# A change to a kernel

A Trainium2 kernel in raw Bass. Each change is traced through the code before it is run; then its result is given, and at the end why.

## The inputs

The reference program's inputs, by name, type and shape:

~~~text
L0_attn_y_all: float32 [4, 2048, 256]
L0_attn_Wq: float32 [64, 256]
L0_attn_bq: float32 [64]
L0_attn_Wk: float32 [64, 256]
L0_attn_bk: float32 [64]
L0_attn_Wv: float32 [64, 256]
L0_attn_bv: float32 [64]
L0_attn_Wo: float32 [256, 64]
L0_attn_bo: float32 [256]
L0_ffn_weight: float32 [256, 256]
L0_ffn_bias: float32 [256]
L1_attn_W_Q: float32 [256, 256]
L1_attn_W_K: float32 [256, 256]
L1_attn_W_V: float32 [256, 256]
L1_attn_W_O: float32 [256, 256]
L1_ffn_W_r: float32 [256, 256]
L1_ffn_W_k: float32 [256, 256]
L1_ffn_W_v: float32 [256, 256]
L1_ffn_mu_r: float32 [256]
L1_ffn_mu_k: float32 [256]
~~~

## The kernel

This version passes the check below. Parts that the changes do not touch are left out, as marked.

~~~python
from contextlib import ExitStack
import numpy as np
import concourse.bass as bass
from concourse import mybir
ALU = mybir.AluOpType
ACT = mybir.ActivationFunctionType
AX = mybir.AxisListType
F32 = mybir.dt.float32
F16 = mybir.dt.float16
BF16 = mybir.dt.bfloat16
I32 = mybir.dt.int32
FP8 = mybir.dt.float8e4
P = 128
B, T, D = 4, 2048, 256
NT = T // P
CH = 512
NQ = T // CH
TPC = CH // P
DC = D // P
EPS = 1e-5
NEG = -1e38
HALF = 64
DK0 = 64
H, DK1 = 16, 16
HG = 4
NHG = H // HG
VW = DK1 + 1
STORED = ((0, 0, 1), (0, 1, 0))
PARTS = 2
PROWS = len(STORED[0]) * DK1
LIFT = 4.0
PSTEPS = 4
UNIT1 = 32768.0
REST = 2 * DK1
MAXROWS = 2
RROWS = REST + MAXROWS
KRING, QRING = 6, 4
STEPS = [(q, kbs) for q in range(NQ) for kbs in [*[(kb,) for kb in range(TPC * q + 1)],
                                                 (TPC * q + 1, TPC * q + 3), (TPC * q + 2,)]]
STEP_AT = {(q, kb): n for n, (q, kbs) in enumerate(STEPS) for kb in kbs}
NSTEP = len(STEPS)
PAIRS0 = [(q, kp) for q in range(NQ) for kp in range(TPC * (q + 1) // 2)]
PAIR_AT = {s: n for n, s in enumerate(PAIRS0)}
CHUNKS = [(b, q) for b in range(B) for q in range(NQ)]
def span(q, kb):
    return max(0, kb - TPC * q) * P
def width(i, c):
    return CH if c < i // TPC else (i % TPC + 1) * P
def chunk_no(b, q):
    return NQ * b + q
def before(b, q, back=1):
    n = chunk_no(b, q) - back
    return CHUNKS[n] if n >= 0 else None
def lane(b, q):
    return q % 2 if b == 0 else 0
def shared(b, q):
    if b == 0:
        return before(b, q, 2) if q >= 2 else None
    return (0, NQ - 2) if (b, q) == (1, 0) else before(b, q)
def parts_slot(b, bl):
    return bl if b == 0 else bl % 2
def parts_before(b, q, bl):
    if b == 0:
        return (0, q - 1, bl) if q else None
    if bl >= 2:
        return (b, q, bl - 2)
    pb, pq = before(b, q)
    return (pb, pq, bl if pb == 0 else bl + 2)
def block_no(b, hg, q):
    return NHG * NQ * b + NQ * hg + q
def block_before(b, hg, q, back):
    n = block_no(b, hg, q) - back
    if n < 0:
        return None
    bb, rest = divmod(n, NHG * NQ)
    return (bb, *divmod(rest, NQ))
def step_no(b, hg, k):
    return (b * NHG + hg) * NSTEP + k
def step_before(b, hg, k, back):
    n = step_no(b, hg, k) - back
    if n < 0:
        return None
    g, kk = divmod(n, NSTEP)
    return (g // NHG, g % NHG, kk)
def first_step(q):
    return STEP_AT[q, 0]
def final_step(q):
    return STEP_AT[q, TPC * q + 2]
def score_jobs(k):
    q, kbs = STEPS[k]
    if kbs[0] == TPC * q + 2:
        half = CH - span(q, kbs[0])
        return [[(pair, kbs[0], half * pair, half) for pair in range(HG // 2)]]
    jobs = []
    for pair in range(HG // 2):
        pieces, at = [], 0
        for kb in kbs:
# ... lines 98 to 101 left out
def scored_with(b, hg, c):
    return [("scores", (b, hg, k, j)) for k in sorted({STEP_AT[NQ - 1, kb] for kb in range(TPC * c, TPC * (c + 1))})
            for j in range(len(score_jobs(k)))]
def scored_for(b, hg, q):
    return [("scores", (b, hg, k, j)) for k in range(STEP_AT[q, TPC * q], final_step(q) + 1)
            for j in range(len(score_jobs(k)))]
def max_units(b, hg, q):
    return [(b, hg, i, c, g) for i in range(TPC * q, TPC * (q + 1)) for c in range(q + 1) for g in range(HG // 2)
            if c < q or i % TPC in (0, 3) or (i % TPC == 1 and g == 0)]
def max_pieces(i, c, g):
    if c == i // TPC and i % TPC == 0:
        return [(g, i, 0, P), (g, i + 2, P, 3 * P)]
    if c == i // TPC and i % TPC == 1:
        return [(pair, i, 2 * P * pair, 2 * P) for pair in range(HG // 2)]
    return [(g, i, 0, width(i, c))]
BATCH = 600.0
UNIT = BATCH / 40
LEAD = 85.0
PACE0, AHEAD0 = 150.0, 50.0
PACE1, AHEAD1 = 150.0, -110.0
HOP = 0.25
SWITCH = {("F", "R"): 0.31, ("F", "C"): 0.31, ("R", "F"): 0.15, ("R", "C"): 0.15, ("C", "F"): 0.14, ("C", "R"): 0.14,
          ("F", "H"): 0.31, ("R", "H"): 0.15, ("C", "H"): 0.14, ("H", "C"): 0.14, ("H", "F"): 0.14, ("H", "R"): 0.14}
STICK = 100.0
PATIENCE = 0.25
STRETCH, WAYS, MOVE = 25.0, 16, 10.0
HOMES = {"D": (0, 2, 4), "E": (0, 1, 2, 3, 4, 5, 6), "P": (6, 5, 4, 3, 2, 1, 0), "O": (6,), "V": (7,)}
FAR_M, FAR_S = 2, 2
scored, paired = [], []
class State:
    def __init__(self, left, listed, jobs):
        self.left = left
        self.ready = {e: [] for e in ("PE", "DVE", "ACT", "POOL", "SP")}
        for name in listed:
            if not left[name]:
                self.ready[jobs[name][0]].append(name)
        self.ready_at = dict.fromkeys(listed, 0.0)
        self.free_at = dict.fromkeys(self.ready, 0.0)
        self.order = {e: [] for e in self.ready}
        self.vacant = [0.0] * 8
        self.home, self.tenants, self.start = {}, {}, {}
        self.now, self.mode, self.todo, self.work = 0.0, None, len(listed), 0.0
    def copy(self):
        new = State({}, (), {})
        new.now, new.mode, new.todo, new.work = self.now, self.mode, self.todo, self.work
        new.left, new.ready_at, new.free_at = dict(self.left), dict(self.ready_at), dict(self.free_at)
        new.home, new.start, new.vacant = dict(self.home), dict(self.start), list(self.vacant)
        new.ready = {e: list(names) for e, names in self.ready.items()}
        new.order = {e: list(names) for e, names in self.order.items()}
        new.tenants = {n: list(names) for n, names in self.tenants.items()}
        return new
class Order:
    def __init__(self):
        self.jobs = {}
        self.listed = []
    def add(self, eng, kind, item, key, time, *after, lat=0.0, claim=None, free=None, mode=None):
        name = (kind, item)
        assert name not in self.jobs, name
        self.jobs[name] = (eng, key, time, lat, [a for a in after if a is not None and a[1] is not None],
                           claim, free, mode)
        self.listed.append(name)
    def run(self):
        jobs = self.jobs
        for name, (_, _, _, _, after, _, free, _) in jobs.items():
# ... lines 166 to 192 left out
    def weights(self, at, way):
        kinds = sorted({name[0] for name in self.listed if self.jobs[name][0] == "PE"})
        if way == 0:
            return {}
        by = np.random.RandomState(WAYS * at + way).uniform(-MOVE, MOVE, len(kinds))
        return dict(zip(kinds, by))
# ... lines 199 to 202 left out
        now, mode, todo = state.now, state.mode, state.todo
        def possible(name):
            at, claim = ready_at[name], jobs[name][5]
            if claim == "D":
                return max(at, min(max(vacant[n], vacant[n + 1]) for n in HOMES[claim]))
            return max(at, sorted(vacant[n] for n in HOMES[claim])[claim == "E"]) if claim else at
# ... lines 209 to 275 left out
        state.now, state.mode, state.todo = now, mode, todo
def chunk_jobs(o, b, q):
    at = [BATCH * (b - 1) + PACE0 * q + AHEAD0]
    def key(step=1.0):
        at[0] += step
        return at[0]
    c = (b, q)
    p, p2, same = before(b, q), before(b, q, 2), shared(b, q)
    add = o.add
    def norm(ln, *after):
        add("DVE", "stats", (ln, *c), key(), 1.75, *after, ("norm", same and (ln, *same)), ("root", same and (ln, *same)))
        add("POOL", "root", (ln, *c), key(), 1.33, ("stats", (ln, *c)), ("norm", same and (ln, *same)))
        old = (2, *same) if ln == 0 and same else (ln - 1, *c) if ln else None
        add("DVE", "norm", (ln, *c), key(), 1.3, ("root", (ln, *c)),
            ("turn", old))
    def turn(ln, *after):
        add("PE", "turn", (ln, *c), key(), 0.87, ("norm", (ln, *c)), lat=0.1, claim="D", mode="F")
        add("ACT", "turned", (ln, *c), key(), 1.05, ("turn", (ln, *c)), *after, free=("turn", (ln, *c)))
    def both(ln):
        return (("turned", (ln, *c)),)
# ... lines 296 to 330 left out
        old = divmod(n - 2, len(PAIRS0)) if n >= 2 else None
        old = old and (old[0], *PAIRS0[old[1]])
# ... lines 333 to 358 left out
    norm(2, ("addf", (*c, 0)), ("addf", (*c, 1)))
    add("SP", "store x2", c, key(), 0.1, ("addf", (*c, 0)), ("addf", (*c, 1)), lat=3.0)
    turn(2, ("QK0", c), ("V0", c))
    for t in range(TPC):
        n = TPC * chunk_no(b, q) + t - 2
        old = (*CHUNKS[n // TPC], n % TPC) if n >= 0 else None
# ... lines 365 to 368 left out
    for bl in range(4):
        there = parts_before(b, q, bl)
        add("PE", "RT", (*c, bl), key(), 0.43, ("RT", p and (*p, bl)), *[("roped", (*c, t)) for t in range(TPC)], ("put", there), lat=0.1,
            claim="P", mode="F")
        add("ACT", "hi", (*c, bl), key(0.3), 0.49, ("RT", (*c, bl)), ("put", there))
        add("DVE", "res", (*c, bl), key(0.3), 0.61, ("hi", (*c, bl)), free=("RT", (*c, bl)))
        add("SP", "put", (*c, bl), key(0.9), 0.5, ("res", (*c, bl)), lat=4.0)
    for n in range(2):
        add("PE", "V1", (*c, n), key(), 1.71, *both(2), lat=0.1, claim="P", mode="F")
        add("ACT", "v1", (*c, n), key(), 0.5, ("V1", (*c, n)), ("put v", p), free=("V1", (*c, n)))
    add("SP", "put v", c, key(), 0.4, ("v1", (*c, 0)), ("v1", (*c, 1)), lat=4.0)
def head_jobs(o, b, hg):
    add = o.add
    for q in range(NQ):
        pos = BATCH * b + UNIT * (10 * hg + q * (q + 1) // 2)
        me = (b, hg, q)
        slot = block_before(b, hg, q, KRING)
        add("SP", "load k", me, pos - LEAD - 25, 0.15, ("put", (b, q, 2 * (hg // 2) + 1)),
            *(scored_with(*slot) if slot else []), lat=4.5)
        slot = block_before(b, hg, q, QRING)
        add("SP", "load q", me, pos - LEAD - 25, 0.15, ("put", (b, q, 2 * (hg // 2))),
            *(scored_for(*slot) if slot else []), lat=4.5)
        slot = block_before(b, hg, q, 2 * NQ)
        add("SP", "load v", me, pos - 25, 0.1, ("put v", (b, q)),
            *([("values", n[:3]) for _, n in scored_with(*slot) if n[3] == 0] if slot else []), lat=4.0)
        old = block_before(b, hg, q, 1)
        units = max_units(b, hg, q)
        for n, unit in enumerate(units):
# ... lines 397 to 402 left out
            far = paired[-1 - FAR_M] if len(paired) > FAR_M else None
            add("PE", "max", unit, key, 0.215 * size + (0.09 * len(pieces) if c == q else 0), ("load q", me),
                ("load k", (b, hg, c)), ("max d", far and (*far, 1)), lat=0.1, claim="E", mode="R")
            for odd in range(2):
                add("DVE", "max d", (*unit, odd), key, 0.07 * reads + 0.533 * size, ("max", unit),
                    ("nmax", block_before(b, hg, q, 2)), free=(("max", unit), odd))
        end = pos - LEAD + UNIT * (q + 1)
        add("DVE", "nmax", me, end, 0.8, *[("max d", (*unit, odd)) for unit in units for odd in range(2)], ("turnmax", old))
        add("PE", "turnmax", me, end - 20, 0.07, ("nmax", me), lat=0.1, claim="P", mode="C")
        add("DVE", "turnmax d", me, end - 20, 0.13, ("turnmax", me), ("rows", block_before(b, hg, q, 2)),
            free=("turnmax", me))
        add("SP", "rows", me, end - 20, 0.3, ("turnmax d", me), lat=2.6)
        for k in range(first_step(q), final_step(q) + 1):
            kbs = STEPS[k][1]
            key = pos + UNIT * kbs[0] / TPC
            diagonal = kbs[0] >= TPC * q
            two = step_before(b, hg, k, PSTEPS)
            exps = []
            for j, pieces in enumerate(score_jobs(k)):
                size = sum(cols for *_, cols in pieces) / CH
                scored.append((b, hg, k, j))
                far = scored[-1 - FAR_S] if len(scored) > FAR_S else None
                add("PE", "scores", (b, hg, k, j), key + j, 0.215 * size + (0.09 * len(pieces) if diagonal else 0),
                    ("rows", me), *[("load k", (b, hg, c)) for c in sorted({kb // TPC for kb in kbs})],
                    ("exp", far and (*far, 1)), lat=0.1, claim="E", mode="R")
                for odd in range(2):
                    exps.append(("exp", (b, hg, k, j, odd)))
                    add("ACT", *exps[-1], key + j + odd / 2, 0.05 + 0.427 * size,
                        ("scores", (b, hg, k, j)), ("values", two), lat=0.1, free=(("scores", (b, hg, k, j)), odd))
            size = sum(CH - span(q, kb) for kb in kbs) / CH
            add("PE", "values", (b, hg, k), key + 5, 0.84 * size, *exps,
                ("load v", (b, hg, kbs[0] // TPC)), ("values", (b, hg, k - 1) if kbs[0] else None), lat=0.1,
                claim="V" if kbs[0] == 0 else None, mode="C")
        end = pos + UNIT * (q + 1)
        add("ACT", "copy out", me, end - 20, 0.49, ("values", (b, hg, final_step(q))),
            ("turnout", block_before(b, hg, q, 2)), free=("values", (b, hg, first_step(q))))
        add("PE", "turnout", me, end + 2, 0.43, ("copy out", me), lat=0.1, claim="P", mode="F")
        add("DVE", "out", me, end + 2, 0.63, ("turnout", me), ("put att", block_before(b, hg, q, 2)),
            free=("turnout", me))
        add("SP", "put att", me, end + 2, 0.1, ("out", me), lat=3.0)
def tail_jobs(o, b, q):
    at = [BATCH * (b + 1) + PACE1 * q + AHEAD1]
    def key(step=1.0):
        at[0] += step
        return at[0]
    c = (b, q)
    p, p2 = before(b, q), before(b, q, 2)
    add = o.add
    lent = (0, NQ - 1) if c == (0, 0) else None
    add("SP", "load x2", c, key(), 0.1, ("store x2", c), ("store y", p2),
        *[("put", (0, NQ - 1, bl)) for bl in (2, 3) if c in ((0, 0), (0, 1))], lat=4.0)
    add("SP", "load att", c, key(), 0.1, *[("put att", (b, hg, q)) for hg in range(NHG)],
        ("turn", p and ("A", *p)), lat=4.0)
    def turn(ln, source, *after):
        add("PE", "turn", (ln, *c), key(), 0.87, source, lat=0.1, claim="D", mode="F")
        add("ACT", "turned", (ln, *c), key(), 1.05, ("turn", (ln, *c)), *after, free=("turn", (ln, *c)))
    def both(ln):
        return (("turned", (ln, *c)),)
    turn("A", ("load att", c), *[("V", p and (*p, n)) for n in range(2)],
         *[("QK1", lent and (*lent, t)) for t in range(TPC)], *[("V1", lent and (*lent, n)) for n in range(2)])
    for n in range(2):
        add("PE", "WO1", (*c, n), key(), 1.71, *both("A"), lat=0.1, claim="P", mode="F")
        add("DVE", "add1", (*c, n), key(), 0.62, ("WO1", (*c, n)), ("load x2", c), free=("WO1", (*c, n)))
    add("DVE", "stats", (3, *c), key(), 1.75, ("add1", (*c, 0)), ("add1", (*c, 1)), ("norm", p and (3, *p)),
        ("root", p and (3, *p)))
    add("POOL", "root", (3, *c), key(), 1.33, ("stats", (3, *c)), ("norm", p and (3, *p)))
    add("DVE", "norm", (3, *c), key(), 1.3, ("root", (3, *c)), ("turn", p and (3, *p)), ("turn", lent and (2, *lent)))
    add("POOL", "carry", c, key(), 0.2, *[("mix", p and (*p, i)) for i in range(2)],
        *[("prod", p and (*p, i)) for i in range(2)])
    turn(3, ("norm", (3, *c)), ("carry", c))
    for i in (1, 0):
        add("ACT", "prod", (*c, i), key(), 1.2, *both(3), ("carry", c),
            *[(("R", "K")[i], p and (*p, n)) for n in range(2)], *[("RT", lent and (*lent, bl)) for bl in range(4)])
        add("DVE", "mix", (*c, i), key(), 1.33, ("prod", (*c, i)), *both(3))
    for n in range(2):
        add("PE", "K", (*c, n), key(), 1.71, ("mix", (*c, 1)), lat=0.1, claim="P", mode="F")
        add("ACT", "relu", (*c, n), key(), 0.5, ("K", (*c, n)), *[("WO1", (*c, m)) for m in range(2)],
            free=("K", (*c, n)))
        add("POOL", "sq", (*c, n), key(), 1.04, ("relu", (*c, n)))
    for n in range(2):
        add("PE", "R", (*c, n), key(), 1.71, ("mix", (*c, 0)), lat=0.1, claim="P", mode="F")
        add("ACT", "gate", (*c, n), key(), 0.5, ("R", (*c, n)), ("addv", p and (*p, n)),
            lent and (("FFN", lent) if n else ("scores0", (*lent, TPC * NQ // 2 - 1))), free=("R", (*c, n)))
    for n in range(2):
        add("PE", "V", (*c, n), key(), 1.71, ("sq", (*c, 0)), ("sq", (*c, 1)), lat=0.1, claim="P", mode="F")
        add("DVE", "gated", (*c, n), key(), 0.6, ("V", (*c, n)), ("gate", (*c, n)), free=("V", (*c, n)))
        add("POOL", "addv", (*c, n), key(), 1.24, ("gated", (*c, n)))
    add("SP", "store y", c, key(), 0.1, ("addv", (*c, 0)), ("addv", (*c, 1)), lat=3.0)
def schedule():
    o = Order()
    for b, q in CHUNKS:
        chunk_jobs(o, b, q)
    for b in range(B):
        for hg in range(NHG):
            head_jobs(o, b, hg)
    for b, q in CHUNKS:
        tail_jobs(o, b, q)
    return o, o.run()
PLAN, ORDER = schedule()
COUNT, _seen = {}, {}
for _eng in ("PE", "DVE", "ACT", "POOL", "SP"):
    for _kind, _item in ORDER[_eng]:
        _seen[_kind] = _seen.get(_kind, 0) + 1
        COUNT[_kind, _item] = _seen[_kind]
KINDS = [k for k in _seen if k not in ("load x", "store x2", "put", "put v", "load k", "load q", "load v", "rows",
                                       "rows0", "put att", "load att", "load x2", "store y")]
FREED_BY = {"turn": "turned", "V0": "v0", "max0": "max0 d", "turnmax0": "turnmax0 d", "wtotal": "wbase", "scores0": "exp0", "FFN": "ffn",
            "QK1": "rope", "RT": "res", "V1": "v1", "max": "max d", "turnmax": "turnmax d", "scores": "exp",
            "turnout": "out", "WO1": "add1", "R": "gate", "K": "relu", "V": "gated"}
TENANT_BEFORE = {}
# ... lines 513 to 515 left out
REPEAT, FILL, LEAST, FIRST = 0.23, 0.8, 0.7, 14
def repeats():
    out, done, mode = {}, 0.0, None
# ... lines 519 to 531 left out
        mode = md
    return out
VACATED = {n: {} for n in range(8)}
# ... lines 535 to 540 left out
REPEATS = repeats()
def freed(name, n):
    kind, item = name
# ... lines 544 to 555 left out
    def __init__(self, eng, sems):
        self.eng, self.sems, self.made = eng, sems, {}
    def wait_ge(self, sem, count):
        if self.made.get(sem, 0) < count:
            self.made[sem] = count
            self.eng.wait_ge(self.sems[sem], count)
    def job(self, kind, item):
        if item is not None:
            self.wait_ge(kind, COUNT[kind, item])
def build(nc, x_in, y_out, w):
    ctx = ExitStack()
    with ctx:
        def sb(name, shape, dt):
            return ctx.enter_context(nc.sbuf_tensor(name, shape, dt))
        psum = ctx.enter_context(nc.psum_tensor("psum", [P, 8 * CH], F32))
        def bank(n, lo=0, hi=CH, rows=P, row=0):
            return psum[row:row + rows, n * CH + lo:n * CH + hi]
        def home(kind, item):
            return bank(PLAN.home[kind, item][0])
        def two_banks(kind, item):
            n = PLAN.home[kind, item][0]
            return psum[:, n * CH:(n + 2) * CH].rearrange("p (h n) -> p h n", h=2)
        def tiles(ap, size):
            return ap.rearrange("p (t v) -> p t v", v=size)
# ... lines 580 to 584 left out
        ones0 = sb("ones0", [P, P], BF16)
        cos = sb("cos", [P, NT, DK1], F32)
        sin = sb("sin", [P, NT, DK1], F32)
        wqk0 = sb("wqk0", [P, DC, 2 * DK0], F32)
        bqk0 = sb("bqk0", [P, 2], F32)
# ... lines 590 to 620 left out
        rec0 = sb("rec0", [P, TPC], F32)
        mx0 = sb("mx0", [P, 2, TPC, NQ], F32)
        nmax0 = sb("nmax0", [P, 2, TPC], F32)
        nmaxb0 = sb("nmaxb0", [P, 2, MAXROWS, TPC], BF16)
        nmaxT0 = sb("nmaxT0", [MAXROWS * TPC, 2, P], BF16)
        tmp16 = sb("tmp16", [P, 2, 2 * D], F16)
        rcos = sb("rcos", [P, 2, 2 * D], F32)
        roped = sb("roped", [P, TPC, 2 * D], F32)
        parts = sb("parts", [P, 2, PARTS, CH], F16)
        wnorm = sb("wnorm", [P, 4, 2], F32)
        vst = sb("vst", [P, TPC, H, VW], F32)
        kst = sb("kst", [P, KRING, HG // 2, CH], F16)
        qst = sb("qst", [P, QRING, HG // 2, CH], F16)
        vs = sb("vs", [P, 2, NT, HG * VW], F32)
        probs = sb("probs", [P, PSTEPS * HG, CH], F32)
        osb = sb("osb", [P, 2, CH], F32)
        ast = sb("ast", [P, 2, TPC, HG * DK1], F32)
        mx1 = sb("mx1", [P, 2, HG, TPC, NQ], F32)
        nmax1 = sb("nmax1", [P, 2, HG // 2, TPC], F32)
        nmaxb = sb("nmaxb", [P, MAXROWS, 2, HG // 2, TPC], F16)
        nmaxT1 = sb("nmaxT1", [HG * MAXROWS * TPC, 2, P], F16)
        rec = sb("rec", [P, TPC, HG], F32)
        xp = sb("xp", [P, 2, TPC, D], F32)
        attc = sb("attc", [P, TPC, D], F32)
        xn3 = sb("xn3", [P, TPC, D], F32)
        attT = sb("attT", [P, DC, CH], F32)
        x3T = sb("x3T", [P, DC, 1 + CH], F32)
        xrk = sb("xrk", [P, 2, DC, CH], F32)
        gate = sb("gate", [P, 2, 2 * D], F32)
        kact = attT
        lent_parts = xp[:, :, :, :].rearrange("p s t d -> p (s t d)").bitcast(F16)[:, 0:2 * PARTS * CH]
        lent_parts = lent_parts.rearrange("p (r n c) -> p r n c", r=2, n=PARTS)
        def split(b, bl):
            slot = parts_slot(b, bl)
            return parts[:, slot, :, :] if slot < 2 else lent_parts[:, slot - 2, :, :]
        xns, xnTs, qds = (xn, xn3), (xnT, attT), (qd, gate[:, 0, :])
        xqTs = (xqT, gate[:, 1, 0:CH // 2].bitcast(FP8).rearrange("p (c n) -> p c n", c=DC))
        wsquares, wones = xrk[:, 0, :, :], xrk[:, 1, 0, 0:P]
        ropeds = (roped, xrk[:, :, :, :].rearrange("p i c n -> p (i c) n"))
        x2_dram = nc.dram_tensor("x2_dram", [B, T, D], F32, kind="Internal").ap()
        att_dram = nc.dram_tensor("att_dram", [B, T, D], F32, kind="Internal").ap()
        qk_dram = nc.dram_tensor("qk_dram", [B, 2, H, len(STORED[0]), DK1, T], F16, kind="Internal").ap()
        v_dram = nc.dram_tensor("v_dram", [B, NHG, P, NT, HG * VW], F32, kind="Internal").ap()
        names = KINDS + ["weights", "weights f", "weights b", "weights r", "weights q", "weights later", "ones", "const", "ready", "ready later", "chain d", "chain p",
                         "chain s", "spread", "apart"]
        names += [f"load x {i}" for i in range(2)] + [f"store x2 {i}" for i in range(2)]
        names += [f"put {i}" for i in range(4)] + ["put v", "rows0", "load att"]
        names += [f"load k {i}" for i in range(KRING)] + [f"load q {i}" for i in range(QRING)]
        names += [f"rows {i}" for i in range(QRING)] + [f"load v {i} {c}" for i in range(2) for c in range(NQ)]
        names += [f"put att {i}" for i in range(2)]
        names += [f"load x2 {i}" for i in range(2)] + [f"store y {i}" for i in range(2)]
        S = {name: ctx.enter_context(nc.semaphore("s_" + name.replace(" ", "_"))) for name in names}
        W0, W1 = 16 * 8, 16 * 5
        NIDENT, NCONST = 13, 26
        def x_loaded(wt, b, q):
            wt.wait_ge(f"load x {q % 2}", 16 * (chunk_no(b, q) // 2 + 1))
        def x2_stored(wt, b, q):
            wt.wait_ge(f"store x2 {q % 2}", 16 * (chunk_no(b, q) // 2 + 1))
        def y_stored(wt, b, q):
            wt.wait_ge(f"store y {q % 2}", 16 * (chunk_no(b, q) // 2 + 1))
        def x2_loaded(wt, b, q):
            wt.wait_ge(f"load x2 {q % 2}", 16 * (chunk_no(b, q) // 2 + 1))
        def parts_put(wt, b, q, bl):
            wt.wait_ge(f"put {bl}", 16 * len(STORED[0]) * (chunk_no(b, q) + 1))
        def v_put(wt, b, q):
            wt.wait_ge("put v", 16 * NHG * (chunk_no(b, q) + 1))
        def rows0_written(wt, b, q):
            wt.wait_ge("rows0", 32 * (chunk_no(b, q) + 1))
        def k_loaded(wt, b, hg, c):
            n = block_no(b, hg, c)
            wt.wait_ge(f"load k {n % KRING}", 32 * (n // KRING + 1))
        def q_loaded(wt, b, hg, q):
            n = block_no(b, hg, q)
            wt.wait_ge(f"load q {n % QRING}", 32 * (n // QRING + 1))
        def rows_written(wt, b, hg, q):
            n = block_no(b, hg, q)
            wt.wait_ge(f"rows {n % QRING}", 64 * (n // QRING + 1))
        def v_loaded(wt, b, hg, c):
            wt.wait_ge(f"load v {hg % 2} {c}", 16 * ((NHG * b + hg) // 2 + 1))
        def att_put(wt, b, hg, q):
            n = block_no(b, hg, q)
            wt.wait_ge(f"put att {n % 2}", 16 * (n // 2 + 1))
        def att_loaded(wt, b, q):
            wt.wait_ge("load att", 16 * (chunk_no(b, q) + 1))
        def moments(ln, b, q):
            return ln + 4 * lane(b, q) if ln < 3 else 3
        def turned(wt, ln, b, q):
            wt.job("turned", (ln, b, q))
        block = ctx.enter_context(nc.Block())
        @block.sync
        def _(sp):
            wt = Waits(sp, S)
            def cw(a):
                return a.rearrange("(c p) n -> p c n", p=P)
            raw = roped[:, 0, :].rearrange("p (c d) -> p c d", c=DC)
            def load_x(b, q):
                sp.dma_start(xs[:, q % 2, :, :], x_in[b, CH * q:CH * (q + 1), :].rearrange(
                    "(t p) d -> p t d", p=P)).then_inc(S[f"load x {q % 2}"], 16)
            load_x(0, 0)
            for dst, src in [
                (wqk0[:, :, :], cw(w["wqk0"])), (bqk0[0:DK0, :], w["bqk0"]), (bqk0[DK0:P, :], w["bqk0"]),
                (wv0[:, :, :], cw(w["wv0"])),
            ]:
                sp.dma_start(dst, src).then_inc(S["weights"], 16)
            sp.dma_start(raw, cw(w["wf"])).then_inc(S["weights f"], 16)
            load_x(0, 1)
            for rows in (slice(0, DK0), slice(DK0, P)):
                sp.dma_start(wo0[rows, 0:D], w["wo0"]).then_inc(S["weights"], 16)
            sp.dma_start(bf[:, :], w["bf"].rearrange("(a d) -> a d", a=1).broadcast_to([P, D])
                         ).then_inc(S["weights b"], 16)
            for kind, item in ORDER["SP"]:
# ... lines 732 to 738 left out
                elif kind == "store x2":
                    b, q = item
                    wt.job("addf", (b, q, 0))
                    wt.job("addf", (b, q, 1))
                    sp.dma_start(x2_dram[b, CH * q:CH * (q + 1), :].rearrange("(t p) d -> p t d", p=P),
                                 xs[:, q % 2, :, :]).then_inc(S[f"store x2 {q % 2}"], 16)
                elif kind == "rows0":
# ... lines 746 to 749 left out
                    for row in (REST, HALF + REST):
                        sp.dma_start(nm0[row:row + MAXROWS, at, :], nmaxT0[:, at, :]).then_inc(S["rows0"], 16)
                    if item == (0, 0):
                        for dst, src in [(cos, w["cos"]), (sin, w["sin"])]:
                            sp.dma_start(dst[:, :, :], src.rearrange("(t p) d -> p t d", p=P)
                                         ).then_inc(S["weights r"], 16)
                    elif item == (0, NQ - 1):
                        for dst, src in [(wo1, w["wo1"]), (wr, w["wr"]), (wk, w["wk"]), (wv, w["wv"])]:
                            sp.dma_start(dst[:, :, :], cw(src)).then_inc(S["weights later"], 16)
                        sp.dma_start(mu[:, :, :], w["mu"]).then_inc(S["weights later"], 16)
                elif kind == "put":
                    b, q, bl = item
                    half, side = divmod(bl, 2)
                    wt.job("res", item)
                    for n, part in enumerate(STORED[side]):
                        rows = qk_dram[b, side, 8 * half:8 * (half + 1), n, :, CH * q:CH * (q + 1)]
                        sp.dma_start(rows, split(b, bl)[:, part, :]).then_inc(S[f"put {bl}"], 16)
                elif kind == "put v":
                    b, q = item
                    wt.job("v1", (b, q, 0))
                    wt.job("v1", (b, q, 1))
                    for hg in range(NHG):
                        sp.dma_start(v_dram[b, hg, :, TPC * q:TPC * (q + 1), :],
                                     vst[:, :, HG * hg:HG * (hg + 1), :].rearrange("p t h v -> p t (h v)")
                                     ).then_inc(S["put v"], 16)
                elif kind in ("load k", "load q"):
                    b, hg, c = item
# ... lines 777 to 780 left out
                    if side:
                        slot, into = n % KRING, kst
                        old = block_before(b, hg, c, KRING)
                        users = scored_with(*old) if old else []
                    else:
                        slot, into = n % QRING, qst
                        old = block_before(b, hg, c, QRING)
                        users = scored_for(*old) if old else []
# ... lines 789 to 792 left out
                    for odd in range(2):
                        heads = slice(HG * hg + odd, HG * (hg + 1), 2)
                        of = qk_dram[b, side, heads, :, :, cols].rearrange("g n d t -> n d g t")
                        sp.dma_start(into[HALF * odd:HALF * odd + PROWS, slot, :, :],
                                     of.rearrange("n d g t -> (n d) g t")).then_inc(loaded, 16)
                elif kind == "load v":
                    b, hg, c = item
                    v_put(wt, b, c)
                    old = block_before(b, hg, c, 2 * NQ)
                    for _, user in scored_with(*old) if old else []:
                        wt.job("values", user[:3])
                    sp.dma_start(vs[:, hg % 2, TPC * c:TPC * (c + 1), :],
                                 v_dram[b, hg, :, TPC * c:TPC * (c + 1), :]).then_inc(S[f"load v {hg % 2} {c}"], 16)
                elif kind == "rows":
                    n = block_no(*item)
                    wt.job("turnmax d", item)
                    for odd in range(2):
                        for row in range(MAXROWS):
                            at = 8 * (2 * row + odd)
                            sp.dma_start(qst[HALF * odd + PROWS + row:HALF * odd + PROWS + row + 1, n % QRING, :, :],
                                         nmaxT1[at:at + 8, n % 2, :]).then_inc(S[f"rows {n % QRING}"], 16)
                elif kind == "put att":
                    b, hg, q = item
                    n = block_no(*item)
                    wt.job("out", item)
                    sp.dma_start(att_dram[b, CH * q:CH * (q + 1), HG * DK1 * hg:HG * DK1 * (hg + 1)].rearrange(
                        "(t p) v -> p t v", p=P), ast[:, n % 2, :, :]).then_inc(S[f"put att {n % 2}"], 16)
                elif kind == "load att":
                    b, q = item
                    for hg in range(NHG):
                        att_put(wt, b, hg, q)
                    old = before(b, q)
                    if old:
                        wt.job("turn", ("A", *old))
                    sp.dma_start(attc[:, :, :], att_dram[b, CH * q:CH * (q + 1), :].rearrange(
                        "(t p) d -> p t d", p=P)).then_inc(S["load att"], 16)
                elif kind == "load x2":
                    b, q = item
                    if (b, q) in ((0, 0), (0, 1)):
                        for bl in (2, 3):
                            parts_put(wt, 0, NQ - 1, bl)
                    x2_stored(wt, b, q)
                    old = before(b, q, 2)
                    if old:
                        y_stored(wt, *old)
                    sp.dma_start(xp[:, q % 2, :, :], x2_dram[b, CH * q:CH * (q + 1), :].rearrange(
                        "(t p) d -> p t d", p=P)).then_inc(S[f"load x2 {q % 2}"], 16)
                elif kind == "store y":
                    b, q = item
                    wt.job("addv", (b, q, 0))
                    wt.job("addv", (b, q, 1))
                    sp.dma_start(y_out[b, CH * q:CH * (q + 1), :].rearrange("(t p) d -> p t d", p=P),
                                 xp[:, q % 2, :, :]).then_inc(S[f"store y {q % 2}"], 16)
                else:
                    raise AssertionError(kind)
            y_stored(wt, B - 1, NQ - 2)
            y_stored(wt, B - 1, NQ - 1)
        @block.gpsimd
        def _(pool):
            wt = Waits(pool, S)
            done = S["const"]
            fresh = [(ident[:, :], 0.0), (identh[:, :, :], 0.0), (maskk[:, :, :], 0.0), (maskq[:, :, :], 0.0),
                     (ones0[:, :], 0.0), (mhalf[:, :], -0.5), (nm0[:, :, :], 0.0), (bvcol[:, :], 1.0),
                     (vst[:, :, :, DK1:VW], 1.0), (wo0[:, D:D + 1], 1.0)]
            n = 0
            for rows, value in fresh:
# ... lines 859 to 989 left out
        def _(act):
            wt = Waits(act, S)
            def cw(a):
                return a.rearrange("(c p) n -> p c n", p=P)
            for dst, src in [(bv0[:, :], w["bv0"].rearrange("(d a) -> d a", a=1)),
                             (boc[:, :], w["bo0"].rearrange("(a d) -> a d", a=1).broadcast_to([P, D]))]:
                act.dma_start(dst, src).then_inc(S["weights"], 16)
            for dst, src in [
                (wqk1[:, :, :], cw(w["wqk1"])), (wv1[:, :, :], cw(w["wv1"])),
            ]:
                act.dma_start(dst, src).then_inc(S["weights q"], 16)
            for kind, item in ORDER["ACT"]:
                if kind == "turned":
# ... lines 1003 to 1085 left out
                elif kind == "v1":
# ... lines 1087 to 1091 left out
                    act.activation(vst[:, 2 * n:2 * n + 2, :, 0:DK1].rearrange("p t h d -> p (t h) d"),
                                   tiles(home("V1", item), DK1), ACT.Copy).then_inc(S["v1"], 1)
                elif kind == "exp":
                    b, hg, k, j, odd = item
# ... lines 1096 to 1102 left out
                    else:
                        half = pieces[0][3]
                        dst = probs[:, at + odd:at + HG:2, 0:half]
                        src = src.rearrange("p (g n) -> p g n", n=half)
                    act.activation(dst, src, ACT.Exp, scale=DK1 ** -0.5 / LIFT ** 2).then_inc(S["exp"], 1)
                elif kind == "copy out":
                    b, hg, q = item
# ... lines 1110 to 1147 left out
        def _(dve):
            wt = Waits(dve, S)
            links = [0]
            def link(ins):
                links[0] += 1
                ins.then_inc(S["chain d"], 1)
                wt.wait_ge("chain d", links[0])
# ... lines 1155 to 1172 left out
            def later_weights():
                wt.wait_ge("weights later", W1)
                dve.tensor_scalar(wv[:, :, :], wv[:, :, :], 0.5, None, ALU.mult).then_inc(S["ready later"], 1)
                dve.tensor_scalar(omu[:, :, :], mu[:, :, :], -1.0, 1.0, ALU.mult, ALU.add
                                  ).then_inc(S["ready later"], 1)
            for kind, item in ORDER["DVE"]:
# ... lines 1179 to 1301 left out
                elif kind == "rope":
# ... lines 1303 to 1310 left out
                    wt.job("QK1", item)
                    half = DK1 // 2
                    src = home("QK1", item).rearrange("p (h d) -> p h d", d=DK1)
                    to_cos = rcos[:, t % 2, :].rearrange("p (h d) -> p h d", d=DK1)
                    to_sin = ropeds[lane(b, q)][:, t, :].rearrange("p (h d) -> p h d", d=DK1)
                    cs = cos[:, TPC * q + t, :].unsqueeze(1)
                    sn = sin[:, TPC * q + t, :].unsqueeze(1)
                    dve.tensor_tensor(to_cos, src, cs.broadcast_to([P, 2 * H, DK1]), ALU.mult)
                    dve.tensor_tensor(to_sin[:, :, 0:half], src[:, :, half:DK1],
                                      sn[:, :, 0:half].broadcast_to([P, 2 * H, half]), ALU.mult)
                    dve.tensor_tensor(to_sin[:, :, half:DK1], src[:, :, 0:half],
                                      sn[:, :, half:DK1].broadcast_to([P, 2 * H, half]), ALU.mult
                                      ).then_inc(S["rope"], 1)
                elif kind == "res":
# ... lines 1325 to 1328 left out
                elif kind == "max d":
# ... lines 1330 to 1333 left out
                    pieces = max_pieces(i, c, g)
                    src = PLAN.home["max", item[:5]][odd]
                    if pieces[0][0] == pieces[-1][0]:
                        for _, tile, at, cols in pieces:
                            ins = dve.tensor_reduce(mx1[:, n % 2, 2 * g + odd, tile % TPC, c:c + 1],
                                                    bank(src, at, at + cols), AX.X, ALU.max)
                    else:
                        cols = pieces[0][3]
                        ins = dve.tensor_reduce(mx1[:, n % 2, odd:HG:2, i % TPC, c],
                                                tiles(bank(src, 0, cols * len(pieces)), cols), AX.X, ALU.max)
                    ins.then_inc(S["max d"], 1)
                elif kind == "nmax":
# ... lines 1346 to 1351 left out
                    for odd in range(2):
                        ins = dve.tensor_reduce(nmax1[:, odd, :, :], mx1[:, n % 2, odd:HG:2, :, 0:q + 1], AX.X, ALU.max,
                                                negate=True)
                    link(ins)
                    link(dve.tensor_scalar(nmaxb[:, 0, :, :, :], nmax1[:, :, :, :], 1.0 / UNIT1, None, ALU.mult))
                    ins = dve.scalar_tensor_tensor(out=nmaxb[:, 1, :, :, :].rearrange("p o g t -> p (o g t)"),
                                                   in0=nmax1[:, :, :, :].rearrange("p o g t -> p (o g t)"), scalar=1.0 / UNIT1,
                                                   in1=nmaxb[:, 0, :, :, :].rearrange("p o g t -> p (o g t)"),
                                                   op0=ALU.mult, op1=ALU.subtract)
                    ins.then_inc(S["nmax"], 1)
                elif kind == "turnmax d":
                    b, hg, q = item
                    n = block_no(*item)
                    old = block_before(b, hg, q, 2)
                    if old:
                        rows_written(wt, *old)
                    wt.job("turnmax", item)
                    dve.tensor_copy(nmaxT1[:, n % 2, :], home("turnmax", item).bitcast(F16)[0:32, 0:P]
                                    ).then_inc(S["turnmax d"], 1)
                elif kind == "out":
                    b, hg, q = item
                    n = block_no(*item)
                    old = block_before(b, hg, q, 2)
                    if old:
                        att_put(wt, *old)
                    wt.job("turnout", item)
                    wt.job("out", block_before(b, hg, q, 1))
                    ps = home("turnout", item).rearrange("p (t h v) -> p t h v", t=TPC, h=HG)
                    link(dve.reciprocal(rec[:, :, :], ps[:, :, :, DK1]))
                    dve.tensor_tensor(ast[:, n % 2, :, :].rearrange("p t (h v) -> p t h v", h=HG),
                                      ps[:, :, :, 0:DK1], rec[:, :, :].unsqueeze(3).broadcast_to([P, TPC, HG, DK1]),
                                      ALU.mult).then_inc(S["out"], 1)
                elif kind == "add1":
                    b, q, n = item
                    x2_loaded(wt, b, q)
                    wt.job("WO1", item)
                    x = xp[:, q % 2, 2 * n:2 * n + 2, :].rearrange("p t d -> p (t d)")
                    dve.tensor_tensor(x, home("WO1", item), x, ALU.add).then_inc(S["add1"], 1)
                elif kind == "mix":
                    b, q, i = item
                    turned(wt, 3, b, q)
                    wt.job("prod", item)
                    for c in range(DC):
                        ins = dve.scalar_tensor_tensor(out=xrk[:, i, c, :], in0=x3T[:, c, 1:1 + CH],
                                                        scalar=mu[:, i, c:c + 1], in1=xrk[:, i, c, :],
                                                        op0=ALU.mult, op1=ALU.add)
                    ins.then_inc(S["mix"], 1)
                elif kind == "gated":
                    b, q, n = item
                    wt.job("gate", item)
                    wt.job("V", item)
                    dve.scalar_tensor_tensor(out=gate[:, n, :], in0=gate[:, n, :], scalar=1.0, in1=home("V", item),
                                             op0=ALU.add, op1=ALU.mult).then_inc(S["gated"], 1)
                else:
                    raise AssertionError(kind)
        @block.tensor
        def _(pe):
            wt = Waits(pe, S)
            def claimed(kind, item):
                for old, n in TENANT_BEFORE.get((kind, item), ()):
                    wt.job(*freed(old, n))
            wt.wait_ge("const", NIDENT)
            wt.wait_ge("chain d", 1)
            def repeat(kind, item):
                n, old, times = REPEATS[kind, item]
                if old:
                    wt.job(*freed(old, n))
                wt.wait_ge("const", NIDENT + 1)
                for _ in range(times):
                    pe.matmul(bank(n).rearrange("p (a b) -> p a b", b=P), identb[:, :],
                              identb[:, :].unsqueeze(1).broadcast_to([P, CH // P, P]), start=True, stop=True)
            for kind, item in ORDER["PE"]:
                if (kind, item) in REPEATS:
                    repeat(kind, item)
                claimed(kind, item)
                if kind == "turn":
                    ln, b, q = item
                    if ln == "A":
                        att_loaded(wt, b, q)
                        src = attc
                    else:
                        wt.job("norm", item)
                        src = xn3 if ln == 3 else xns[lane(b, q)]
                    two = two_banks(kind, item)
                    for c in range(DC):
                        for t in range(TPC):
                            ins = pe.transpose(two[:, c, P * t:P * (t + 1)], src[:, t, P * c:P * (c + 1)], ident[:, :])
                    ins.then_inc(S["turn"], 1)
                elif kind == "QK0":
                    b, q = item
                    wt.wait_ge("weights", W0)
                    turned(wt, 0, b, q)
                    for c in range(DC):
                        ins = pe.matmul(home(kind, item), wqk0[:, c, :],
                                        xnTs[lane(b, q)][:, c, :], start=(c == 0), stop=(c == DC - 1))
                    ins.then_inc(S["QK0"], 1)
                elif kind == "V0":
                    b, q = item
                    wt.wait_ge("weights", W0)
                    turned(wt, 0, b, q)
                    ps = home(kind, item)
                    for t in range(TPC):
                        for c in range(DC):
                            ins = pe.matmul(ps[:, DK0 * t:DK0 * (t + 1)], xnTs[lane(b, q)][:, c, P * t:P * (t + 1)], wv0[:, c, :],
                                            start=(c == 0), stop=(c == DC - 1))
# ... lines 1457 to 1488 left out
                elif kind == "scores0":
# ... lines 1490 to 1507 left out
                    if 2 * kp >= TPC * q:
                        for part in range(2):
                            for odd in range(2):
                                rows = slice(HALF * odd, HALF * (odd + 1))
                                lo = span(q, 2 * kp + odd) - off
                                upto = HALF * (part + 1)
                                ins = pe.matmul(two[:, odd, lo:lo + upto], identh[rows, part, :],
                                                maskk[rows, part, 0:upto], start=False, stop=(part == 1))
                    ins.then_inc(S["scores0"], 1)
                elif kind == "values0":
# ... lines 1518 to 1708 left out
def rope_tables():
    theta = (np.float32(1.0) / np.float32(10000.0) ** (np.arange(0, DK1, 2, dtype=np.float32) / np.float32(DK1)))
    angle = np.outer(np.arange(T, dtype=np.float32), theta.astype(np.float32)).astype(np.float32)
    angle = np.concatenate([angle, angle], axis=-1)
    sign = np.where(np.arange(DK1) < DK1 // 2, np.float32(-1), np.float32(1))
    return np.cos(angle).astype(np.float32), (np.sin(angle) * sign).astype(np.float32)
# ... lines 1715 to 1727 left out
def kernel(**inputs):
    import concourse.bacc as bacc
    from concourse.bass_utils import run_bass_kernel_spmd
    nc = bacc.Bacc("TRN2", target_bir_lowering=False, num_devices=1)
    x, w = arrays(inputs)
    x_in = nc.dram_tensor("x_in", x.shape, F32, kind="ExternalInput").ap()
    aps = {k: nc.dram_tensor("w_" + k, v.shape, F32, kind="ExternalInput").ap() for k, v in w.items()}
    y = nc.dram_tensor("y_out", (B, T, D), F32, kind="ExternalOutput").ap()
    build(nc, x_in, y, aps)
    r = run_bass_kernel_spmd(nc, [{"x_in": x, **{"w_" + k: v for k, v in w.items()}}], core_ids=[0])
    return r.results[0]["y_out"]
~~~

## The check

Each version is built for the chip and then run in the instruction-level simulator with its race detector on. The run must end, and the outputs must be finite and agree with the reference within bounds. A version can fail by a data race, a semaphore race, a deadlock, NaN or inf, wrong values, a read of memory that it has not written, or a refusal by the build. The simulator fills memory that was never written with NaN and refuses most reads of bytes that still belong to an earlier tile. The race detector takes semaphore waits and drains, with what follows from them, as order. Queue order serves between TensorE's matmuls and transposes, except in the row-tile case below; on another engine it does not order a compute instruction's write after an earlier compute instruction's read, whatever the distance. It also counts as data races, when nothing orders them, two engines on one PSUM bank and 32-partition quadrant, reads included; two matmuls from different row tiles of one tiling mode into one bank and quadrant; and two Pool instructions in which different Q7 cores both read or both write the same 16 partitions, the cores being counted from each operand's start partition. A wait on an engine's compute instruction covers its earlier compute instructions. Most reads of SBUF or PSUM bytes last written under another tensor's name are refused, padding included.

## Change 1, to the kernel above

~~~diff
--- before.py
+++ after.py
@@ -42,6 +42,7 @@
 PAIRS0 = [(q, kp) for q in range(NQ) for kp in range(TPC * (q + 1) // 2)]
 PAIR_AT = {s: n for n, s in enumerate(PAIRS0)}
 CHUNKS = [(b, q) for b in range(B) for q in range(NQ)]
+LAST_CHUNK, LAST_BLOCK = (B - 1, NQ - 1), (B - 1, NHG - 1, NQ - 1)
 def span(q, kb):
     return max(0, kb - TPC * q) * P
 def width(i, c):
@@ -439,7 +440,8 @@
         add("PE", "turnout", me, end + 2, 0.43, ("copy out", me), lat=0.1, claim="P", mode="F")
         add("DVE", "out", me, end + 2, 0.63, ("turnout", me), ("put att", block_before(b, hg, q, 2)),
             free=("turnout", me))
-        add("SP", "put att", me, end + 2, 0.1, ("out", me), lat=3.0)
+        if me != LAST_BLOCK:
+            add("SP", "put att", me, end + 2, 0.1, ("out", me), lat=3.0)
 def tail_jobs(o, b, q):
     at = [BATCH * (b + 1) + PACE1 * q + AHEAD1]
     def key(step=1.0):
@@ -451,10 +453,11 @@
     lent = (0, NQ - 1) if c == (0, 0) else None
     add("SP", "load x2", c, key(), 0.1, ("store x2", c), ("store y", p2),
         *[("put", (0, NQ - 1, bl)) for bl in (2, 3) if c in ((0, 0), (0, 1))], lat=4.0)
-    add("SP", "load att", c, key(), 0.1, *[("put att", (b, hg, q)) for hg in range(NHG)],
-        ("turn", p and ("A", *p)), lat=4.0)
+    add("SP", "load att", c, key(), 0.1, *[("put att", (b, hg, q)) for hg in range(NHG) if (b, hg, q) != LAST_BLOCK],
+        ("turn", ("A", *p) if p and c != LAST_CHUNK else None), lat=4.0)
+    direct = ("out", LAST_BLOCK if c == LAST_CHUNK else None)
     def turn(ln, source, *after):
-        add("PE", "turn", (ln, *c), key(), 0.87, source, lat=0.1, claim="D", mode="F")
+        add("PE", "turn", (ln, *c), key(), 0.87, source, direct if ln == "A" else None, lat=0.1, claim="D", mode="F")
         add("ACT", "turned", (ln, *c), key(), 1.05, ("turn", (ln, *c)), *after, free=("turn", (ln, *c)))
     def both(ln):
         return (("turned", (ln, *c)),)
@@ -642,6 +645,7 @@
         rec = sb("rec", [P, TPC, HG], F32)
         xp = sb("xp", [P, 2, TPC, D], F32)
         attc = sb("attc", [P, TPC, D], F32)
+        attl = sb("attl", [P, TPC, D], F32)
         xn3 = sb("xn3", [P, TPC, D], F32)
         attT = sb("attT", [P, DC, CH], F32)
         x3T = sb("x3T", [P, DC, 1 + CH], F32)
@@ -820,11 +824,13 @@
                 elif kind == "load att":
                     b, q = item
                     for hg in range(NHG):
-                        att_put(wt, b, hg, q)
+                        if (b, hg, q) != LAST_BLOCK:
+                            att_put(wt, b, hg, q)
                     old = before(b, q)
-                    if old:
+                    if old and item != LAST_CHUNK:
                         wt.job("turn", ("A", *old))
-                    sp.dma_start(attc[:, :, :], att_dram[b, CH * q:CH * (q + 1), :].rearrange(
+                    into, upto = (attl, HG * DK1 * (NHG - 1)) if item == LAST_CHUNK else (attc, D)
+                    sp.dma_start(into[:, :, 0:upto], att_dram[b, CH * q:CH * (q + 1), 0:upto].rearrange(
                         "(t p) d -> p t d", p=P)).then_inc(S["load att"], 16)
                 elif kind == "load x2":
                     b, q = item
@@ -1378,7 +1384,8 @@
                     wt.job("out", block_before(b, hg, q, 1))
                     ps = home("turnout", item).rearrange("p (t h v) -> p t h v", t=TPC, h=HG)
                     link(dve.reciprocal(rec[:, :, :], ps[:, :, :, DK1]))
-                    dve.tensor_tensor(ast[:, n % 2, :, :].rearrange("p t (h v) -> p t h v", h=HG),
+                    into = attl[:, :, HG * DK1 * hg:HG * DK1 * (hg + 1)] if item == LAST_BLOCK else ast[:, n % 2, :, :]
+                    dve.tensor_tensor(into.rearrange("p t (h v) -> p t h v", h=HG),
                                       ps[:, :, :, 0:DK1], rec[:, :, :].unsqueeze(3).broadcast_to([P, TPC, HG, DK1]),
                                       ALU.mult).then_inc(S["out"], 1)
                 elif kind == "add1":
@@ -1429,6 +1436,9 @@
                     if ln == "A":
                         att_loaded(wt, b, q)
                         src = attc
+                        if (b, q) == LAST_CHUNK:
+                            wt.job("out", LAST_BLOCK)
+                            src = attl
                     else:
                         wt.job("norm", item)
                         src = xn3 if ln == 3 else xns[lane(b, q)]
~~~

### Trace

1. The hunks, in order.
- Constants: `LAST_CHUNK` = (1, 3), `LAST_BLOCK` = (1, 3, 3).
- `head_jobs`: the job "put att" is dropped for (1, 3, 3); touches `ORDER["SP"]`, semaphore `put att 1`, `att_dram`.
- `tail_jobs`: "load att" loses its dependency on that put and, for (1, 3), on ("turn", ("A", 1, 2)); "turn" A gains `direct`.
- New SBUF tensor `attl`, [128, 4, 256] F32.
- SP "load att": skips `att_put` for (1, 3, 3), skips the turn wait for (1, 3), loads columns `0:upto` into `attl`.
- DVE "out": the last block writes `attl` instead of `ast[:, n % 2]`.
- PE "turn" A for (1, 3): waits on "out" of `LAST_BLOCK`, reads `attl`.

2. Does the plan still form? `add` keeps `[a for a in after if a is not None and a[1] is not None]`. For other chunks `direct` is ("out", None) and is filtered; for ln = 3 the argument is None and is filtered. `("turn", None)` for (0, 0) and (1, 3) is filtered too. Does any job still name ("put att", (1, 3, 3))? "out" names `block_before(b, hg, q, 2)`; `block_no(1, 3, 3)` = 16 + 12 + 3 = 31 is the largest block, so "out" names at most block 29. "load att" for (1, 3) now lists hg = 0, 1, 2 only. No dangling name is left. `run`, `repeats` and `freed` are partly left out.

3. Does `direct` make a cycle? ("out", (1, 3, 3)) depends on "turnout" of block 31 and "put att" of block 29, all head jobs. None depends on a tail job of (1, 3). The turn of (1, 3) already followed this "out" through "put att" and "load att"; the edge is now shorter.

4. Semaphore `put att`. `att_put` waits for `16 * (n // 2 + 1)` on `put att {n % 2}`. Blocks 0 and 1 wait 16 each; block 15 waits 128 on slot 1; block 29 waits 240 on slot 1; block 30 waits 256 on slot 0. Slot 1 now gets blocks 1, 3, …, 29: 15 puts, 240 in all. Only block 31 would ask 256 of slot 1, and that wait is skipped. For chunk (1, 3) the waits are blocks 19, 23, 27: 160, 192, 224 on slot 1. "out" of block 31 waits for block 29 at 240, which is reached. The closing waits of SP are `y_stored` only. Puts on one slot stay serial: put n waits on "out" n, which waits `att_put` of n − 2.

5. Semaphore `load att`, the wait that goes with the removed block. `att_loaded` waits `16 * (chunk_no + 1)`: 16 for (0, 0), 112 for (1, 2), 128 for (1, 3). Before the change, load n + 1 waited on ("turn", ("A", previous)), and that turn waited `att_loaded` of the previous chunk. So load n had fully landed before load n + 1 was issued. With `if old and item != LAST_CHUNK`, that wait is gone for load 7, chunk (1, 3). It served two ends: the reuse of `attc`, which `attl` now removes, and the separation of increments on the single semaphore `S["load att"]`. Load 7 still does `.then_inc(S["load att"], 16)`.

6. What else holds load 7 behind load 6? Load 6, chunk (1, 2), waits for puts of blocks 18, 22, 26, 30. Load 7 waits for blocks 19, 23, 27 only, all done well before block 30. In the plan, load 7 depends on no tail job of chunk (1, 2). Two of the orders possible on SP are these.
- Load 7 is placed first. It is ready once put 27 lands, while load 6 is not ready until put 30. Load 5 needs block 29 and load 4 needs block 28, since chunk (1, q) needs block 28 + q. So load 7 is ready before loads 4, 5 and 6. If the list scheduler issues it as soon as SP is free, the semaphore holds 64 from batch 0 plus 16 from load 7 = 80. That is exactly the count PE waits for at the turn of (1, 0).
- Load 7 is placed by key after load 6. Its key is 1200 + 450 − 110 + 2 = 1542, against 1392 for load 6. The keys of the last head jobs are near 600 + 15·40 = 1200. Whether keys hold back a ready job is decided in left-out lines.

7. First order, followed through. The turn A of (1, 0) does `att_loaded(wt, 1, 0)`, a wait for 80, met by load 7 alone. Load 4 also raises the same semaphore and nothing orders it against that wait. PE then reads `attc` with no order to load 4's write: it sees the data of chunk (0, 3) or a half-written tile. The wait at 80 is met by a different increment from the one meant, and it precedes the unordered read in PE's stream.

8. Second order, followed through. Load 6 is issued, then load 7. Between them SP would need a wait implying that load 6 has landed, such as one implying the turn of (1, 2). Candidates are "store y" (1, 2), which waits `addv`, and "load x2" (1, 3), which waits `y_stored` of (1, 1). The latter implies the turn of (1, 1) only. "store y" (1, 2) comes at the end of that chunk's tail, while load 7 has long been ready, so it is unlikely to stand before it. Both loads then raise `load att` with no order, and the wait at 112 can be filled in part by load 7. The Trainium skill, DMA: Bandwidth & Descriptors, states that completion is not FIFO per issuing engine, and that with two DMAs in flight on one semaphore the later one's early engine completions can fill the earlier one's count. The hazard stands in this order too.

9. The bytes of `attl`. `upto` = 4·16·3 = 192. The load writes columns 0:192 from `att_dram[1, 1536:2048, 0:192]`, written by puts 19, 23, 27, each waited. DVE writes columns 192:256 for hg = 3. The ranges are disjoint and together cover 256. The transposes read `src[:, t, 0:128]` and `src[:, t, 128:256]` after `att_loaded` at 128 and `wt.job("out", LAST_BLOCK)`. A count of 128 needs all eight loads, so this read is ordered.

10. Operands and space. `into` is [128, 4, 64] with row step 256; `"p t (h v) -> p t h v"` only splits the last dim into [128, 4, 4, 16], an SBUF output with one PSUM input. Its neighbour `link(dve.reciprocal(...))` is unchanged. The DMA has runs of 768 B on both sides. `attl` adds 4096 B per partition; the total cannot be formed, as many allocations are left out, so a refusal for space stays possible only.

11. Weighing. The data paths of `attl` close. The removed turn wait leaves load 7 unordered against earlier loads on the one semaphore `load att`. In the likely schedule its 16 meets a wait meant for an earlier chunk. The semaphore fault is met at that wait, ahead of the race on `attc` and of wrong values. The forecast is a semaphore race on `load att`, with a data race on `attc` as second.

Verdict before the run: it fails with a semaphore race (chance of passing: 10 in 100).

### Result

The version failed with a semaphore race.

~~~text
SemaphoreRace: PE (I-37665) waits for semaphore $191 s_load_att >= 208, which can be met by SP (I-2347) (incremented it to 208) and also by SP (I-2358) (incremented it to 224): on hardware the wait may pass after either.
~~~

## Trying a fix

Step 5 names the fault: without the turn wait, the last load shares `load att` unordered. With `B = 4` the wait at 208 belongs to chunk (3, 0), number 12; its load and that of (3, 3) bring the counts 208 and 224. The last load needs its own semaphore.

~~~diff
--- before.py
+++ after.py
@@ -669,5 +669,5 @@
                          "chain s", "spread", "apart"]
         names += [f"load x {i}" for i in range(2)] + [f"store x2 {i}" for i in range(2)]
-        names += [f"put {i}" for i in range(4)] + ["put v", "rows0", "load att"]
+        names += [f"put {i}" for i in range(4)] + ["put v", "rows0", "load att", "load att last"]
         names += [f"load k {i}" for i in range(KRING)] + [f"load q {i}" for i in range(QRING)]
         names += [f"rows {i}" for i in range(QRING)] + [f"load v {i} {c}" for i in range(2) for c in range(NQ)]
@@ -706,5 +706,8 @@
             wt.wait_ge(f"put att {n % 2}", 16 * (n // 2 + 1))
         def att_loaded(wt, b, q):
-            wt.wait_ge("load att", 16 * (chunk_no(b, q) + 1))
+            if (b, q) == LAST_CHUNK:
+                wt.wait_ge("load att last", 16)
+            else:
+                wt.wait_ge("load att", 16 * (chunk_no(b, q) + 1))
         def moments(ln, b, q):
             return ln + 4 * lane(b, q) if ln < 3 else 3
@@ -832,5 +835,6 @@
                     into, upto = (attl, HG * DK1 * (NHG - 1)) if item == LAST_CHUNK else (attc, D)
                     sp.dma_start(into[:, :, 0:upto], att_dram[b, CH * q:CH * (q + 1), 0:upto].rearrange(
-                        "(t p) d -> p t d", p=P)).then_inc(S["load att"], 16)
+                        "(t p) d -> p t d", p=P)).then_inc(
+                            S["load att last" if item == LAST_CHUNK else "load att"], 16)
                 elif kind == "load x2":
                     b, q = item
~~~

The other fifteen loads stay serial through the turn A waits, so `load att` climbs to 240 one load at a time, and the early load of (3, 3) counts only on `load att last`. One more semaphore is needed; 28 names follow `load att`, number 191, so it probably fits below 256. The columns of `attl` are disjoint and both writers are waited for. A second fault in left-out lines is the remaining risk. Chance of passing: 91 in 100.

The patched version passed the check.

The run confirms that `load att last` closes the race and that the extra semaphore fits; the patched version was not run on a chip. The patch cures the fault: a wait on `load att` can no longer count the last load. It adds no order, so the early load into `attl` stays, at the price of one semaphore. No other printed wait shows the same slip.

## Why change 1 failed

For a wait for at least a count on a semaphore such as `load att`, raised by 16 per load and waited for load by load, an increment that it did not count is safe only when ordered after the wait or after the increments that it counted. The last load was ordered after neither; before the change `wt.job("turn", ("A", *old))` gave that order. The Trainium skill, DMA: Bandwidth & Descriptors, adds that two DMAs in flight can fill each other's count, so on a chip PE could transpose stale or partly landed `attc`.

The trace in hindsight. Step 5 decided it, and steps 6 and 7 traced the order; the trace took `B` as 2, but it is 4.
- Steps 1 to 9: "(1, 3)", "(1, 3, 3)" are (3, 3), (3, 3, 3); the other chunks written (1, q) are (3, q), and `att_dram[1, …]` in step 9 is batch 3.
- Step 2: "31 is the largest block": 63; "at most block 29": 61. Blocks 31 and 29 of step 3 are likewise 63 and 61.
- Step 4: "15 puts, 240": 31 puts, 496; "160, 192, 224": 416, 448, 480. The skipped wait is block 63's, at 512, and its "out" waits for block 61 at 496. Blocks "19, 23, 27" (steps 4, 6, 9) are 51, 55, 59.
- Steps 5, 9: "128 for (1, 3)" is right for that chunk, but the last chunk is (3, 3), whose wait in the failing version is 256, sixteen loads. Loads 4 to 7 (steps 5 to 8, 11) are loads 12 to 15.
- Steps 6, 7: "64 from batch 0 plus 16", "= 80": 192 from batches 0 to 2 plus 16, 208; "1542", "1392": 2742, 2592. Blocks "18, 22, 26, 30" are 50, 54, 58, 62; "28 + q" is 60 + q; the last head keys lie near 2400, not 1200; the stale data is that of chunk (2, 3), not (0, 3).
- Step 8: "the wait at 112": 240.

Steps 6 and 8 rested on left-out lines; the wait at 208 shows the last load issued beside that of (3, 0), not after that of (3, 2). The patched version settles the space doubt of step 10, and the race on `attc` did not show in it.

To carry over. When a DMA moves to a new buffer and its buffer-reuse wait is dropped, check whether that wait also kept one DMA in flight on a semaphore counted cumulatively. Read the batch count from the constants before computing the counts.
